# A change to a kernel

A Trainium2 kernel in raw Bass. Each change is traced through the code before it is run; then its result is given, and at the end why.

## The inputs

From the reference program:

~~~python
kernel_name = 'mk_conv_preact_d2_conv_nchw256_49dd4a'
_drawn_inputs = setup_inputs
def setup_inputs(seed: int = 0):
    np.random.seed(seed)
    _w = jnp.asarray
    def _rec_inputs():
        import jax
        import jax.numpy as jnp
        _gk = jax.random.key(seed)
        x = -0.0002023 + 1 * jax.random.normal(jax.random.fold_in(_gk, 1), (8, 256, 56, 56), jnp.float32)
        return x
    x = _rec_inputs()
    def _L0_conv_setup():
        import jax, jax.numpy as jnp
        import numpy as np
        KH, KW = (3, 3)
        PAD = 1
        STRIDE = 1
        IN_CH, OUT_CH = (256, 256)
        SPARSITY = 0.9
        key = jax.random.key(seed)
        kx, kw, km = jax.random.split(key, 3)
        x = jax.random.normal(kx, (8, IN_CH, 56, 56), dtype=jnp.float32)
        in_feats = IN_CH * KH * KW
        w_dense = jax.random.normal(kw, (OUT_CH, in_feats), dtype=jnp.float32) * 0.05
        mask = (jax.random.uniform(km, (OUT_CH, in_feats)) > SPARSITY).astype(jnp.float32)
        weight = w_dense * mask
        return {'x': x, 'weight': weight}
    _L0_conv_all = _L0_conv_setup()
    _L0_conv_in = {k: v for k, v in _L0_conv_all.items() if k in ('weight', )}
    del _L0_conv_all
    def _L1_conv_setup():
        import jax, jax.numpy as jnp
        from jax import lax
        import numpy as np
        WS = 4
        DIM = 8
        HEADS = 32
        TOT = 256
        CIN = 256
        COUT = 256
        NS = 1
        BN_EPS = 1e-05
        def _avg_pool5(x):
            s = lax.reduce_window(x, 0.0, lax.add, (1, 1, 5, 5), (1, 1, 1, 1), [(0, 0), (0, 0), (2, 2), (2, 2)])
            return s / 25.0
        key = jax.random.key(seed)
        k0, k1, k2 = jax.random.split(key, 3)
        B, H, W = (4, 192, 192)
        x = jax.random.normal(k0, (B, CIN, H, W), jnp.float32)
        qkv_w = jax.random.normal(k1, (3 * TOT, CIN), jnp.float32) * 0.02
        proj_w = jax.random.normal(k2, (COUT, TOT * (1 + NS)), jnp.float32) * 0.02
        bn_gamma = jnp.ones((COUT,), jnp.float32)
        bn_beta = jnp.zeros((COUT,), jnp.float32)
        bn_mean = jnp.zeros((COUT,), jnp.float32)
        bn_var = jnp.ones((COUT,), jnp.float32)
        return {'x': x, 'qkv_w': qkv_w, 'proj_w': proj_w, 'bn_gamma': bn_gamma, 'bn_beta': bn_beta, 'bn_mean': bn_mean, 'bn_var': bn_var}
    _L1_conv_all = _L1_conv_setup()
    _L1_conv_in = {k: v for k, v in _L1_conv_all.items() if k in ('qkv_w', 'proj_w', 'bn_gamma', 'bn_beta', 'bn_mean', 'bn_var', )}
    del _L1_conv_all
    return {
        "x": x,
        "L0_conv_weight": _L0_conv_in["weight"],
        "L1_conv_qkv_w": _L1_conv_in["qkv_w"],
        "L1_conv_proj_w": _L1_conv_in["proj_w"],
        "L1_conv_bn_gamma": _L1_conv_in["bn_gamma"],
        "L1_conv_bn_beta": _L1_conv_in["bn_beta"],
        "L1_conv_bn_mean": _L1_conv_in["bn_mean"],
        "L1_conv_bn_var": _L1_conv_in["bn_var"],
    }
def setup_inputs(seed=0):
    import zlib
    import numpy as np
    out = dict(_drawn_inputs(seed))
    spreads = {'L1_conv_bn_gamma': (1.0, 0.6),
     'L1_conv_bn_beta': (0.0, 0.1),
     'L1_conv_bn_mean': (0.0, 0.1),
     'L1_conv_bn_var': (1.0, 0.6)}
    factors = {}
    for name, (base, spread) in spreads.items():
        noise = np.random.default_rng([zlib.crc32(name.encode()), seed]).standard_normal(out[name].shape)
        drawn = base * np.exp(spread * noise) if base else spread * noise
        out[name] = jnp.asarray(drawn.astype(out[name].dtype))
    for name, factor in factors.items():
        out[name] = (out[name] * factor).astype(out[name].dtype)
    return out
~~~

## The kernel

This version passes the check below. Parts that the changes do not touch are left out, as marked.

~~~python
import numpy as np
import concourse.bass as bass
from concourse import mybir
from contextlib import ExitStack
F32 = mybir.dt.float32
F32R = mybir.dt.float32r
ALU = mybir.AluOpType
ACT = mybir.ActivationFunctionType
AXIS = mybir.AxisListType
B, C, H, W = 8, 256, 56, 56
P = 128
KT = C // P
MT = C // P
HW = H * W
TAPS = 3
PADW = W + 2
PRODUCTS = (1, 2, 0, 3)
FIRST_PRODUCTS = (0, 3, 1, 2)
TAP_SCALE = (1.0, 0.5, 0.5, 1.0)
PARTS = ((0, 0), (0, 1), (1, 0))
PAIRS = W // 2
CONV_H = 14
CONV_CHUNKS = H // CONV_H
CONV_IN = CONV_H + 2
CONV_N = CONV_H * PAIRS
CONV_D = KT * CONV_IN * PAIRS
CONV_STEPS = CONV_CHUNKS * len(PRODUCTS)
ALL_STEPS = B * CONV_STEPS
XP_STEPS = 2 * CONV_CHUNKS - 1
TAPS_K = KT * TAPS * C
WS = 4
TOK = WS * WS
WIN_PER_ROW = W // WS
ROWS = H // WS
ROW_TOK = WIN_PER_ROW * TOK
NWIN = 8
TT = NWIN * TOK
WINDOWS = ROWS * WIN_PER_ROW
TILES = -(-WINDOWS // NWIN)
CHUNKS = 7
CHUNK = HW // CHUNKS
FIRST_PARTS = ((0, 4), (4, CHUNKS))
DIM = 8
G = 2 * C // P
QUADS = P // 32
HEADS_Q = 32 // DIM
PLACES = 4
QW = HEADS_Q * (DIM + 1)
HEADS_B = G * HEADS_Q
SLOTS = NWIN + 1
GN_GROUP = C // 32
GN_EPS = 1e-5
BN_EPS = 1e-5
DEN_EPS = 1e-15
POOL_SCALE = 1.0 / 25.0
HEAD_ROWS = ROWS - 2
HEAD = HEAD_ROWS * ROW_TOK
DMA = 16
SET_UP = 5
WARM_GROUP_NORM, WARM_FIRST_TILE, WARM_TILE, WARM_START = 4, 16, 12, 22
CONSTS = 10
BANK_Q = 0
BANK_KV = 1
BANK_O = 2
BANK_A = 4
BANK_G = 2
BANK_IDLE = 3
BANK_C = ((4, 5), (6, 7))
def conv_bank(v, mt):
    c, kk = v // len(PRODUCTS) % CONV_CHUNKS, v % len(PRODUCTS)
    if v < CONV_STEPS:
        return BANK_C[kk % 2][mt]
    if (c, kk) == (0, len(PRODUCTS) - 1):
        return (BANK_O, BANK_Q)[mt]
    if (c, kk) == (1, 0):
        return (BANK_KV, BANK_C[0][1])[mt]
    return BANK_C[kk % 2][mt]
def product_of(v):
    return (FIRST_PRODUCTS if v < len(PRODUCTS) else PRODUCTS)[v % len(PRODUCTS)]
def tile_units(t):
    return 2 if (t + 1) * NWIN <= WINDOWS else 1
def parts_of_tile(t):
    first, end = t * NWIN, min((t + 1) * NWIN, WINDOWS)
    while first < end:
        row, col = divmod(first, WIN_PER_ROW)
        n = min(end - first, WIN_PER_ROW - col)
        yield row, col, n, first - t * NWIN
        first += n
STATS_AT = {(1 + (i + 1) // 4, (i + 1) % 4): i for i in range(CHUNKS)}
PAIRS_Q = -(-TILES // 2)
LOOPED = TILES - 5
FIRST_LOOPED = 1
SLOT_LEAD, SLOT_FIRST, SLOT_LOOP, SLOT_OUT = 160, 68, 80, (68, 44)
def gn0_of(img):
    return 2 * img - 1 if img else 0
def gn1_of(img):
    return 2 * img + 2 if img < B - 1 else 2 * img + 1
def build(nc, x, w_conv, w_q, w_kv, w_proj, bn, gavg, pool_m, ident, hmask, vinit, out):
    ctx = ExitStack()
    with ctx:
        def sb(name, shape, dtype=F32):
            return ctx.enter_context(nc.sbuf_tensor(name, shape, dtype))
        def sem(name):
            return ctx.enter_context(nc.semaphore(name))
        wc = sb("wc", [P, 2, 4, KT * TAPS, C], F32R)
        wq = sb("wq", [P, 2, KT, C], F32R)
        wkv = sb("wkv", [P, 2, KT, 2 * C], F32R)
        wp = sb("wp", [P, QUADS, C])
        bnp = sb("bnp", [P, 4, MT])
        gav = sb("gav", [P, P])
        poolm = sb("poolm", [TT, TT], F32R)
# ... lines 112 to 118 left out
        qmaskp = sb("qmaskp", [P, 2])
        xs = sb("xs", [P, 2, KT, HW])
        xp = sb("xp", [P, KT, CONV_IN, PADW])
        dp = sb("dp", [P, 2, 2, CONV_D], F32R)
        st0 = sb("st0", [P, KT, CHUNKS, 6])
        st1 = sb("st1", [P, KT, 2 * CONV_CHUNKS, 6])
        mv = sb("mv", [P, KT, 2])
        dev = sb("dev", [P, 8, KT])
# ... lines 127 to 138 left out
        qs = sb("qs", [P, G, 2, 2 * TT])
        kv_part = sb("kv_part", [TT, 2, 2 * C], F32R)
        kr = sb("kr", [TT, 2, 2 * C])
        ve = sb("ve", [TT, 2, PLACES, 2, C // DIM * (DIM + 1)])
# ... lines 143 to 148 left out
        ps = ctx.enter_context(nc.psum_tensor("ps", [P, 8, 512], F32))
# ... lines 150 to 152 left out
        wq_raw = at[:].rearrange("p q e n -> p (q e n)")[:, 0:KT * C].rearrange("p (k o) -> p k o", k=KT)
        wspace = xs[:, 1].rearrange("p k n -> p (k n)")
        wraw = wspace[:, 0:TAPS * TAPS_K].rearrange("p (a x o) -> p a x o", x=TAPS, o=C)
        wsum = wspace[:, TAPS * TAPS_K:(TAPS + 1) * TAPS_K].rearrange("p (a o) -> p a o", o=C)
        wouter = qs[:].rearrange("p m e n -> p (m e n)")[:, 0:TAPS_K].rearrange("p (a o) -> p a o", o=C)
        wprod = (wraw[:, :, 0, :], wsum, wraw[:, :, 1, :], wraw[:, :, 2, :])
        x_first_loaded = [[sem(f"x_first_loaded{kt}{i}") for i in range(len(FIRST_PARTS))] for kt in range(KT)]
        x_loaded = sem("x_loaded")
        x_tail_loaded = sem("x_tail_loaded")
# ... lines 162 to 176 left out
        kv_high = sem("kv_high")
        v_ready = sem("v_ready")
        vp_raw = sem("vp_raw")
        q_ready = sem("q_ready")
# ... lines 181 to 187 left out
        d_high = sem("d_high")
        root_ready = sem("root_ready")
        set_up = sem("set_up")
        conv_added = sem("conv_added")
        w_step = sem("w_step")
        w_ready = sem("w_ready")
        xp_ready = sem("xp_ready")
        d_ready = sem("d_ready")
        d_low = sem("d_low")
        gn_in = sem("gn_in")
        gn_step = sem("gn_step")
        gn_var = sem("gn_var")
        st0_done = sem("st0_done")
        st1_done = sem("st1_done")
        bn_ready = sem("bn_ready")
        bn_step = sem("bn_step")
        xh_ready = sem("xh_ready")
        xh_low = sem("xh_low")
        kv_low = sem("kv_low")
        att_w_low = sem("att_w_low")
        masked = sem("masked")
        den_ready = sem("den_ready")
        rcp_ready = sem("rcp_ready")
        ao_ready = sem("ao_ready")
        q_step = sem("q_step")
        qsum_ready = sem("qsum_ready")
        vp_ready = sem("vp_ready")
        out_ready = sem("out_ready")
        block = ctx.enter_context(nc.Block())
        def xs_row(img, mt, row):
            return xs[:, img % 2, mt, row * ROW_TOK:(row + 1) * ROW_TOK]
        def held(eng, value):
            return value if isinstance(value, int) else eng.to_reg(value)
        @block.sync
        def _(sp):
            def load_x(img, part):
                lo, hi, loaded = ((0, HEAD, x_loaded), (HEAD, HW, x_tail_loaded))[part]
                for kt in range(KT):
                    sp.dma_start(xs[:, img % 2, kt, lo:hi], x[img, kt * P:(kt + 1) * P, lo:hi]).then_inc(loaded, DMA)
            def store_row(b, row):
                t = ((row + 1) * WIN_PER_ROW - 1) // NWIN
                sp.wait_ge(out_ready, b * TILES + t + 1)
                for mt in range(MT):
                    sp.dma_start(out[b, mt * P:(mt + 1) * P, row * ROW_TOK:(row + 1) * ROW_TOK],
                                 xs_row(b, mt, row)).then_inc(stored, DMA)
            sp.dma_start(bnp[:], bn).then_inc(bn_loaded, DMA)
            for kt in range(KT):
                for i, (lo, hi) in enumerate(FIRST_PARTS):
                    sp.dma_start(xs[:, 0, kt, lo * CHUNK:hi * CHUNK],
                                 x[0, kt * P:(kt + 1) * P, lo * CHUNK:hi * CHUNK]).then_inc(x_first_loaded[kt][i], DMA)
            sp.dma_start(wraw[:, 0:TAPS], w_conv[:, 0:1]).then_inc(w_loaded, DMA)
# ... lines 239 to 245 left out
            sp.wait_ge(c_loaded, CONSTS * DMA)
            sp.wait_ge(w_ready, len(PRODUCTS))
            load_x(1, 0)
            load_x(1, 1)
            for b in range(B):
                for row in range(ROWS):
                    store_row(b, row)
                    if b + 2 < B and row in (HEAD_ROWS - 1, ROWS - 1):
                        sp.wait_ge(stored, (b * ROWS + row + 1) * (MT * DMA))
                        load_x(b + 2, int(row == ROWS - 1))
            sp.wait_ge(stored, B * MT * ROWS * DMA)
        @block.tensor
        def _(pe):
            def keep_warm(n, bank=BANK_IDLE):
                for _ in range(n):
                    nc.tensor.matmul(ps[:, bank, :], wkv[:, 0, 0, 0:P], wkv[:, 0, 0, :], start=True, stop=True)
            def at_slot(offset):
                pe.addr_align(bass.FETCH_BLOCK_INSTRUCTIONS, offset=offset, max_nops=0)
            def product(v, mt):
                kk = v % len(PRODUCTS)
                k = product_of(v)
                if v < len(PRODUCTS):
                    pe.wait_ge(w_ready, kk + 1)
                pe.wait_ge(d_low, v + 1)
                pe.wait_ge(conv_added, 2 * v + mt + 1)
                n = 0
                for part_w, part_d in PARTS:
                    for kt in range(KT):
                        for dy in range(TAPS):
                            d0 = (kt * CONV_IN + dy) * PAIRS
                            last = nc.tensor.matmul(
                                ps[:, conv_bank(v, mt), 0:CONV_N],
                                wc[:, part_w, k, kt * TAPS + dy, mt * P:(mt + 1) * P],
                                dp[:, kk % 2, part_d, d0:d0 + CONV_N],
                                start=(n == 0), stop=(n == len(PARTS) * KT * TAPS - 1))
                            n += 1
                last.then_inc(conv_done, 1)
            def group_sum(n, s):
                pe.wait_ge(gn_in, 2 * n + s + 1)
                src = mv[:, :, 0] if s == 0 else dev[:, 1, :]
                nc.tensor.matmul(ps[:, BANK_G, s * KT:(s + 1) * KT], gav[:], src,
                                 start=True, stop=True).then_inc(gsum_done, 1)
            def keys_values(n, e):
                pe.wait_ge(xh_low, n)
                for i, (part_w, part_x) in enumerate(PARTS):
                    for kt in range(KT):
                        last = nc.tensor.matmul(ps[0:TT, BANK_KV, :], xt[:, part_x, kt, e, :], wkv[:, part_w, kt, :],
                                                start=(i == 0 and kt == 0), stop=(i == len(PARTS) - 1 and kt == KT - 1))
                last.then_inc(kv_done, 1)
            def q_of_pair(tokens=2 * TT):
                for mt in range(MT):
                    for i, (part_w, part_x) in enumerate(PARTS):
                        for kt in range(KT):
                            last = nc.tensor.matmul(
                                ps[:, BANK_Q, mt * 2 * TT:mt * 2 * TT + tokens],
                                wq[:, part_w, kt, mt * P:(mt + 1) * P],
                                xt[:, part_x, kt, :, :].rearrange("p e t -> p (e t)")[:, 0:tokens],
                                start=(i == 0 and kt == 0), stop=(i == len(PARTS) - 1 and kt == KT - 1))
                last.then_inc(q_done, 1)
            def pooled(n):
                pe.wait_ge(kv_low, n)
                for part in range(2):
                    last = nc.tensor.matmul(ps[0:TT, BANK_KV, :], poolm[:], kv_part[:, part, :],
                                            start=(part == 0), stop=(part == 1))
                last.then_inc(pool_done, 1)
            def keys_times_values(h, e, units):
                for gg in range(2):
                    for r in range(units):
                        for q in range(QUADS):
                            k0 = h * C + gg * P + 32 * q
                            v0 = (gg * QUADS + q) * QW
                            last = nc.tensor.matmul(
                                ps[32 * q:32 * q + 32, BANK_A + 2 * h + r, gg * PLACES * QW:(gg + 1) * PLACES * QW],
                                kr[64 * r:64 * r + 64, e, k0:k0 + 32],
                                ve[64 * r:64 * r + 64, e, :, h, v0:v0 + QW], start=True, stop=True)
                last.then_inc(ktv_done, 1)
            def attend(e, units):
                for u in range(units):
                    for g in range(G):
                        for r in range(2):
                            for c in range(4):
                                w = 4 * u + c
                                k0 = ((g % 2) * PLACES + c) * QW
                                last = nc.tensor.matmul(
                                    ps[32 * c:32 * c + 32, BANK_O + r, (u * G + g) * QW:(u * G + g + 1) * QW],
                                    qs[64 * r:64 * r + 64, g, e, w * 32:w * 32 + 32],
                                    kvm[64 * r:64 * r + 64, g // 2, u, k0:k0 + QW],
                                    start=True, stop=True)
                last.then_inc(att_done, 1)
            def project(e, units, mts=range(MT)):
                n = units * TT // 2
                for mt in mts:
                    for q in range(QUADS):
                        last = nc.tensor.matmul(ps[:, BANK_Q, mt * TT:mt * TT + n],
                                                wp[:, q, mt * P:(mt + 1) * P], at[:, q, e, 0:n],
                                                start=(q == 0), stop=(q == QUADS - 1))
                if mt == MT - 1:
                    last.then_inc(proj_done, 1)
            def turn(units):
                for r in range(2):
                    for u in range(units):
                        last = nc.tensor.transpose(ps[:, BANK_O + r, u * P:(u + 1) * P],
                                                   ao[:, (2 * r + u) * P:(2 * r + u + 1) * P], idn[:])
                    last.then_inc(tr_done, 1)
            def tile(T, pair, e, s=None, v=None):
                def is_tile(d):
                    return s is None or 0 <= s + d < TILES
                def units(d):
                    return 2 if s is None else tile_units(s + d)
                n0, n1, n2, n3, n4 = [held(pe, T + d) for d in range(5)]
                masks, pairs = held(pe, T * 2 + 2), held(pe, pair + 1)
                half = None if v is None else {0: (v - 1, 1), TILES - 3: (v, 0), TILES - 2: (v, 1),
                                               TILES - 1: (v + 1, 0)}.get(s)
                if is_tile(2):
                    pe.wait_ge(xh_low, n3)
                    pe.wait_ge(vp_raw, n2)
                    keys_values(n3, e)
                if s == 0 and v is not None:
                    pe.wait_ge(conv_added, 2 * v + 3)
                pe.wait_ge(w_loaded, DMA)
                pe.wait_ge(masked, masks)
                pe.wait_ge(q_ready, n1)
                pe.wait_ge(qp_ready, n1)
                if is_tile(-1):
                    pe.wait_ge(at_ready, n0)
                attend(e, units(0))
                if is_tile(1):
                    pe.wait_ge(w_loaded, DMA)
                    pe.wait_ge(v_ready, n2)
                    keys_times_values(0, 1 - e, units(1))
                    pe.wait_ge(w_loaded, DMA)
                    pe.wait_ge(vp_ready, n2)
                    keys_times_values(1, 1 - e, units(1))
                if half and s == 0:
                    pe.wait_ge(qraw_ready, pairs - 1)
                    product(*half)
                if e == 0:
                    if is_tile(2) and s != 0:
                        if is_tile(3):
                            pe.wait_ge(xh_low, n4)
                        pe.wait_ge(y_ready, n0)
                        q_of_pair(2 * TT if is_tile(3) else TT // 2)
                elif is_tile(-1):
                    pe.wait_ge(qraw_ready, pairs)
                    if is_tile(-2):
                        pe.wait_ge(y_ready, n0)
                    project(1 - e, 2, (0,) if is_tile(2) else range(MT))
                if half and s == TILES - 1:
                    product(*half)
                pe.wait_ge(ao_ready, n1)
                turn(units(0))
                if half and s == TILES - 2:
                    pe.wait_ge(masked, masks)
                    product(*half)
                if is_tile(2):
                    pooled(n3)
                if e == 1 and is_tile(-1) and is_tile(2):
                    project(1 - e, 2, (1,))
                if s == 0:
                    if half:
                        pe.wait_ge(conv_added, 2 * v + 4)
                    pe.wait_ge(xh_low, n4)
                    pe.wait_ge(qraw_ready, pairs - 1)
                    q_of_pair()
                if e == 0 and is_tile(-1):
                    if is_tile(2):
                        pe.wait_ge(qraw_ready, pairs)
                    else:
                        pe.wait_ge(y_ready, n0)
                    project(1 - e, 2)
                if half and s == TILES - 3:
                    pe.wait_ge(vp_raw, n3)
                    product(*half)
            def first_keys_times_values(b):
                pe.wait_ge(w_loaded, DMA)
                pe.wait_ge(v_ready, b * TILES + 1)
                keys_times_values(0, 0, 2)
                pe.wait_ge(w_loaded, DMA)
                pe.wait_ge(vp_ready, b * TILES + 1)
                keys_times_values(1, 0, 2)
            def attention(b):
                t0 = b * TILES
                v = (b + 1) * CONV_STEPS + len(PRODUCTS) if b + 1 < B else None
                p0 = b * PAIRS_Q + 1
                if b + 1 == B:
                    first_keys_times_values(b)
                if b + 1 == B:
                    at_slot(SLOT_FIRST)
                for s in range(FIRST_LOOPED):
                    tile(t0 + s, p0 + s // 2, s % 2, s, v)
                at_slot(SLOT_LOOP)
                with pe.Fori(0, LOOPED // 2) as i:
                    for e in range(2):
                        tile(t0 + i * 2 + (FIRST_LOOPED + e), p0 + i + (FIRST_LOOPED + e) // 2, (FIRST_LOOPED + e) % 2)
                for s in range(FIRST_LOOPED + LOOPED, TILES):
                    if s - FIRST_LOOPED - LOOPED < len(SLOT_OUT):
                        at_slot(SLOT_OUT[s - FIRST_LOOPED - LOOPED])
                    tile(t0 + s, p0 + s // 2, s % 2, s, v)
            def last_tile(b):
                pe.wait_ge(at_ready, (b + 1) * TILES)
                pe.wait_ge(y_ready, (b + 1) * TILES)
                project(0, 1)
            def first_tile(b):
                pe.wait_ge(xh_low, b * TILES + 1)
                keys_values(b * TILES + 1, 0)
            def second_tile(b):
                pe.wait_ge(xh_low, b * TILES + 2)
                pe.wait_ge(y_ready, b * TILES + 1)
                q_of_pair()
                pe.wait_ge(vp_raw, b * TILES + 1)
                keys_values(b * TILES + 2, 1)
            def later_chunks(b):
                for c in range(1, CONV_CHUNKS):
                    for kk in range(len(PRODUCTS)):
                        v = b * CONV_STEPS + c * len(PRODUCTS) + kk
                        if b >= 1 and (c, kk) == (1, 0):
                            continue
                        if b >= 1 and (c, kk) == (1, 1):
                            product(v, 1)
                            last_tile(b - 1)
                            continue
                        product(v, 0)
                        if b + 1 < B and (c, kk) == (CONV_CHUNKS - 1, 1):
                            group_sum(gn0_of(b + 1), 1)
                        product(v, 1)
                        if b + 1 < B and (c, kk) == (CONV_CHUNKS - 1, 0):
                            group_sum(gn0_of(b + 1), 0)
            def first_chunk(b):
# ... lines 474 to 484 left out
                second_tile(b)
                at_slot(SLOT_LEAD)
                product(v + 3, 0)
                pooled(b * TILES + 2)
                pe.wait_ge(conv_added, 2 * (v + 3) + 4)
                first_keys_times_values(b)
            pe.wait_ge(gav_loaded, DMA)
            for s in range(2):
                group_sum(0, s)
            for _ in range(WARM_START):
                nc.tensor.matmul(ps[:, BANK_IDLE, 0:P], gav[:], gav[:], start=True, stop=True)
            for v in range(len(PRODUCTS)):
                for mt in range(MT):
                    product(v, mt)
# ... lines 499 to 519 left out
        def _(act):
            def root(n):
                act.wait_ge(gn_var, n + 1)
                nc.scalar.activation(dev[:, 3, :], dev[:, 2, :], ACT.Sqrt).then_inc(root_ready, 1)
            def taps_high(k, first=0, end=KT):
                a = slice(first * TAPS, end * TAPS)
                nc.scalar.activation(wc[:, 0, k, a], wprod[k][:, a], ACT.Copy,
                                     scale=TAP_SCALE[k]).then_inc(w_high, 1)
            def split(v):
                act.wait_ge(d_ready, v + 1)
                if v >= 2:
                    act.wait_ge(conv_done, 2 * v - 2)
                nc.scalar.copy(dp[:, v % 2, 0, :], dt[:, v % 2, :]).then_inc(d_high, 1)
            def split_tile(b, t):
                act.wait_ge(xh_ready, b * TILES + t + 1)
                if t >= 2:
                    act.wait_ge(kv_done, b * TILES + t - 1)
                    act.wait_ge(q_done, b * PAIRS_Q + t // 2)
                nc.scalar.copy(xt[:, 0, :, t % 2, :], xh[:, t % 2]).then_inc(xh_high, 1)
            def keys_values(b, t):
                act.wait_ge(kv_done, b * TILES + t + 1)
                if t >= 1:
                    act.wait_ge(pool_done, b * TILES + t)
                nc.scalar.copy(kv_part[:, 0, :], ps[0:TT, BANK_KV, :])
                if t >= 2:
                    act.wait_ge(ktv_done, 2 * (b * TILES + t) - 3)
                nc.scalar.activation(kr[:, t % 2, 0:C], ps[0:TT, BANK_KV, 0:C], ACT.Relu)
                for e in range(PLACES):
                    last = nc.scalar.activation(
                        ve[:, t % 2, e, 0].rearrange("p (n m) -> p n m", m=DIM + 1)[:, :, 0:DIM],
                        ps[0:TT, BANK_KV, C:2 * C].rearrange("p (n m) -> p n m", m=DIM),
                        ACT.Copy, scale=vmask[:, e:e + 1])
                last.then_inc(v_ready, 1)
            def pooled_keys_values(b, t):
                act.wait_ge(pool_done, b * TILES + t + 1)
                nc.scalar.activation(kr[:, t % 2, C:2 * C], ps[0:TT, BANK_KV, 0:C], ACT.Relu, scale=POOL_SCALE)
                if b or t:
                    act.wait_ge(vp_ready, b * TILES + t)
                nc.scalar.activation(vpraw[:], ps[0:TT, BANK_KV, C:2 * C], ACT.Copy, scale=POOL_SCALE).then_inc(vp_raw, 1)
            def q_of_pair(b, i):
                n = 2 * TT if 2 * i + 1 < TILES else TT // 2
                act.wait_ge(q_done, b * PAIRS_Q + i + 1)
                if i >= 1:
                    act.wait_ge(qsum_ready, b * PAIRS_Q + i)
                nc.scalar.copy(qraw[:].rearrange("p (m n) -> p m n", m=MT)[:, :, 0:n],
                               ps[:, BANK_Q, :].rearrange("p (m n) -> p m n", m=MT)[:, :, 0:n]).then_inc(qraw_ready, 1)
            def q_of_tile(b, t):
                act.wait_ge(qraw_ready, b * PAIRS_Q + t // 2 + 1)
                if t >= 2:
                    act.wait_ge(att_done, b * TILES + t - 1)
                n = tile_units(t) * TT // 2
                for a in range(2):
                    last = nc.scalar.activation(
                        qs[:, 0:MT, t % 2, 0:2 * n].rearrange("p m (w a t) -> p m w a t", a=2, t=TOK)[:, :, :, a, :],
                        qraw[:].rearrange("p (m e n) -> p m e n", m=MT, e=2)[:, :, t % 2, 0:n].rearrange(
                            "p m (w t) -> p m w t", t=TOK),
                        ACT.Relu, scale=qmask[:, a:a + 1])
                last.then_inc(q_ready, 1)
            def pooled_q(b, t):
                act.wait_ge(qsum_ready, b * PAIRS_Q + t // 2 + 1)
                if t >= 2:
                    act.wait_ge(att_done, b * TILES + t - 1)
                n = tile_units(t) * TT // 2
                for a in range(2):
                    last = nc.scalar.activation(
                        qs[:, MT:G, t % 2, 0:2 * n].rearrange("p m (w a t) -> p m w a t", a=2, t=TOK)[:, :, :, a, :],
                        qsum[:].rearrange("p (m e n) -> p m e n", m=MT, e=2)[:, :, t % 2, 0:n].rearrange(
                            "p m (w t) -> p m w t", t=TOK),
                        ACT.Relu, scale=qmaskp[:, a:a + 1])
                last.then_inc(qp_ready, 1)
            def batch_norm(b, t):
                n = tile_units(t) * TT // 2
                act.wait_ge(proj_done, b * TILES + t + 1)
                if t >= 2 or b and t == 0:
                    act.wait_ge(out_ready, b * TILES + t - min(t, 1))
                for mt in range(MT):
                    last = nc.scalar.activation(yb[:, t % 2, mt, 0:n], ps[:, BANK_Q, mt * TT:mt * TT + n],
                                                ACT.Identity, bias=bns[:, mt:mt + 1], scale=bni[:, mt:mt + 1])
                last.then_inc(y_ready, 1)
            def turned(b, t):
                n = tile_units(t)
                for r in range(2):
                    act.wait_ge(tr_done, 2 * (b * TILES + t) + r + 1)
                    last = nc.scalar.copy(
                        at[:, 2 * r:2 * r + 2, t % 2, 0:n * 64].rearrange("p a (w t) -> p w a t", t=TOK),
                        ps[:, BANK_O + r, 0:n * P].rearrange("p (w a t) -> p w a t", a=2, t=TOK))
                last.then_inc(at_ready, 1)
# ... lines 607 to 639 left out
            def later_chunks(b):
                for c in range(1, CONV_CHUNKS):
                    for kk in range(len(PRODUCTS)):
                        v = b * CONV_STEPS + c * len(PRODUCTS) + kk
                        if b + 1 < B and (c, kk) == (CONV_CHUNKS - 1, 1):
                            root(gn0_of(b + 1))
                        if v + 2 < ALL_STEPS:
                            split(v + 2)
                        if b >= 1 and (c, kk) == (1, 0):
                            batch_norm(b - 1, TILES - 1)
# ... lines 650 to 683 left out
            nc.scalar.copy(wkv[:, 0], wkv_raw)
            nc.scalar.copy(wq[:, 0], wq_raw).then_inc(att_w_high, 1)
            nc.scalar.copy(poolm[:], poolm_raw).then_inc(y_ready, 1)
            act.wait_ge(bn_step, 9)
            for v in range(2, len(PRODUCTS)):
# ... lines 689 to 708 left out
        def _(dve):
            def step(n, k, ins):
                ins.then_inc(gn_step, 1)
                dve.wait_ge(gn_step, 8 * n + k)
            def channel_stats(n, stats):
                for kt in range(KT):
                    last = nc.vector.bn_aggr(mv[:, kt, :], stats[:, kt, :, :].rearrange("p c s -> p (c s)"))
                last.then_inc(gn_in, 1)
            def group_means(n, dst):
                dve.wait_ge(gn_in, 2 * n + 1)
                dve.wait_ge(gsum_done, 2 * n + 1)
                step(n, 1, nc.vector.tensor_copy(dst[:, 0, :], ps[:, BANK_G, 0:KT]))
                step(n, 2, nc.vector.tensor_tensor(dev[:, 0, :], mv[:, :, 0], dst[:, 0, :], ALU.subtract))
                step(n, 3, nc.vector.tensor_tensor(dev[:, 7, :], dev[:, 0, :], dev[:, 0, :], ALU.mult))
                nc.vector.tensor_tensor(dev[:, 1, :], dev[:, 7, :], mv[:, :, 1], ALU.add).then_inc(gn_in, 1)
            def group_variances(n):
                dve.wait_ge(gsum_done, 2 * n + 2)
                nc.vector.tensor_scalar(dev[:, 2, :], ps[:, BANK_G, KT:2 * KT], GN_EPS, None,
                                        ALU.add).then_inc(gn_var, 1)
            def group_norm_end(n, dst):
                dve.wait_ge(gn_var, n + 1)
                dve.wait_ge(root_ready, n + 1)
                step(n, 4, nc.vector.reciprocal(dev[:, 4, :], dev[:, 3, :]))
                step(n, 5, nc.vector.tensor_tensor(dev[:, 5, :], dev[:, 4, :], dev[:, 2, :], ALU.mult))
                step(n, 6, nc.vector.tensor_tensor(dev[:, 6, :], dev[:, 5, :], dev[:, 3, :], ALU.add))
                step(n, 7, nc.vector.tensor_scalar(dev[:, 7, :], dev[:, 6, :], 0.5, None, ALU.mult))
                step(n, 8, nc.vector.reciprocal(dst[:, 1, :], dev[:, 7, :]))
            def stats_x(img, i):
                for kt in range(KT):
                    last = nc.vector.bn_stats(st0[:, kt, i, :], xs[:, img % 2, kt, i * CHUNK:(i + 1) * CHUNK])
                last.then_inc(st0_done, 1)
            def fill_xp(img, row, rows, to):
                for kt in range(KT):
                    last = nc.vector.tensor_scalar(
                        xp[:, kt, to:to + rows, 1:W + 1],
                        xs[:, img % 2, kt, row * W:(row + rows) * W].rearrange("p (y x) -> p y x", x=W),
                        gn0[:, 0, kt:kt + 1], gn0[:, 1, kt:kt + 1], ALU.subtract, ALU.mult)
                return last
            def xp_of_chunk(img, c):
                if img or c:
                    dve.wait_ge(d_ready, img * CONV_STEPS + c * len(PRODUCTS))
                if c == 0:
                    for col in (0, PADW - 1):
                        nc.vector.memset(xp[:, :, 1:CONV_IN, col], 0.0)
                    nc.vector.memset(xp[:, :, 0, :], 0.0)
                    fill_xp(img, 0, CONV_IN - 1, 1).then_inc(xp_ready, 1)
                else:
                    edge = int(c == CONV_CHUNKS - 1)
                    nc.vector.tensor_copy(xp[:, :, 0:2, :], xp[:, :, CONV_H:CONV_IN, :]).then_inc(xp_ready, 1)
                    dve.wait_ge(xp_ready, img * XP_STEPS + c * 2)
                    if edge:
                        nc.vector.memset(xp[:, :, CONV_IN - 1, :], 0.0)
                    fill_xp(img, c * CONV_H + 1, CONV_H - edge, 2).then_inc(xp_ready, 1)
            def product_inputs(v):
                if v >= ALL_STEPS:
                    return
                (img, c), kk = divmod(v // len(PRODUCTS), CONV_CHUNKS), v % len(PRODUCTS)
                if kk == 0:
                    xp_of_chunk(img, c)
                    dve.wait_ge(xp_ready, img * XP_STEPS + c * 2 + 1)
                if v >= 2:
                    dve.wait_ge(d_low, v - 1)
                d = [xp[:, :, :, j:j + W - 1:2].rearrange("p k y x -> p (k y) x") for j in range(4)]
                in0, in1, op = ((d[0], d[2], ALU.subtract), (d[1], d[2], ALU.add),
                                (d[2], d[1], ALU.subtract), (d[1], d[3], ALU.subtract))[product_of(v)]
                nc.vector.tensor_tensor(dt[:, v % 2, :].rearrange("p (y x) -> p y x", x=PAIRS),
                                        in0, in1, op).then_inc(d_ready, 1)
            def low_parts(v):
                if v >= ALL_STEPS:
                    return
                dve.wait_ge(d_high, v + 1)
                nc.vector.tensor_tensor(dp[:, v % 2, 1, :], dt[:, v % 2, :], dp[:, v % 2, 0, :].bitcast(F32),
                                        ALU.subtract).then_inc(d_low, 1)
            def add_product(v, mt):
                (img, c), kk = divmod(v // len(PRODUCTS), CONV_CHUNKS), v % len(PRODUCTS)
                k = product_of(v)
                dve.wait_ge(conv_done, 2 * v + mt + 1)
                if kk:
                    dve.wait_ge(conv_added, 2 * v + mt + 3)
                pair = xs[:, img % 2, mt, c * (CONV_H * W):(c + 1) * (CONV_H * W)].rearrange("p (n e) -> p n e", e=2)
                for e, op in {0: ((0, ALU.add),), 1: ((0, ALU.add), (1, ALU.add)),
                              2: ((0, ALU.add), (1, ALU.subtract)), 3: ((1, ALU.subtract),)}[k]:
                    last = nc.vector.tensor_tensor(pair[:, :, e], pair[:, :, e],
                                                   ps[:, conv_bank(v, mt), 0:CONV_N], op)
                last.then_inc(conv_added, 1)
                if kk == len(PRODUCTS) - 1:
                    dve.wait_ge(conv_added, 2 * v + mt + 5)
                    for half in range(2):
                        o = c * (CONV_H * W) + half * CONV_N
                        last = nc.vector.bn_stats(st1[:, mt, 2 * c + half, :], xs[:, img % 2, mt, o:o + CONV_N])
                    last.then_inc(st1_done, 1)
            def later_chunks(b):
                for c in range(1, CONV_CHUNKS):
                    for kk in range(len(PRODUCTS)):
                        v = b * CONV_STEPS + c * len(PRODUCTS) + kk
                        at = (c, kk) if b + 1 < B else None
                        if b == 0 or (c, kk) != (1, 0):
                            low_parts(v + 1)
                        if at == (CONV_CHUNKS - 1, 1):
                            group_means(gn0_of(b + 1), gn0)
                        if at == (CONV_CHUNKS - 1, 2):
                            group_norm_end(gn0_of(b + 1), gn0)
                        product_inputs(v + 2)
                        if at == (CONV_CHUNKS - 1, 0):
                            dve.wait_ge(st0_done, (b + 2) * CHUNKS)
                            channel_stats(gn0_of(b + 1), st0)
                        add_product(v, 0)
                        if at == (CONV_CHUNKS - 1, 1):
                            group_variances(gn0_of(b + 1))
                        add_product(v, 1)
                        if at in STATS_AT:
                            if STATS_AT[at] == 0:
                                dve.wait_ge(x_loaded, (b + 1) * (KT * DMA))
                            if STATS_AT[at] == CHUNKS - 1:
                                dve.wait_ge(x_tail_loaded, (b + 1) * (KT * DMA))
                            stats_x(b + 1, STATS_AT[at])
            def first_chunk(b):
                v = (b + 1) * CONV_STEPS
                n = gn1_of(b)
                dve.wait_ge(st1_done, (b + 1) * (CONV_CHUNKS * MT))
                channel_stats(n, st1)
                low_parts(v + 1)
                group_means(n, gn1)
                product_inputs(v + 2)
                add_product(v, 0)
                group_variances(n)
                add_product(v, 1)
                group_norm_end(n, gn1)
                normalize_tile(b, 0)
                low_parts(v + 2)
                tile_low(b, 0)
                normalize_tile(b, 1)
                product_inputs(v + 3)
                tile_low(b, 1)
                add_product(v + 1, 0)
                add_product(v + 1, 1)
                low_parts(v + 3)
                kv_low_part(b, 0)
                product_inputs(v + 4)
                add_product(v + 2, 0)
                normalize_tile(b, 2)
                add_product(v + 2, 1)
                low_parts(v + 4)
                tile_low(b, 2)
                kv_low_part(b, 1)
                product_inputs(v + 5)
                add_product(v + 3, 0)
                mask(b, 0, 0)
                mask(b, 0, 1)
            def normalize_tile(b, t):
                if t >= 2:
                    dve.wait_ge(xh_high, b * TILES + t - 1)
                for row, col, n, first in parts_of_tile(t):
                    for kt in range(KT):
                        last = nc.vector.tensor_scalar(
                            xh[:, t % 2, kt, first * TOK:(first + n) * TOK].rearrange("p (w r c) -> p w r c", r=WS, c=WS),
                            xs_row(b, kt, row).rearrange("p (r w c) -> p w r c", r=WS, c=WS)[:, col:col + n],
                            gn1[:, 0, kt:kt + 1], gn1[:, 1, kt:kt + 1], ALU.subtract, ALU.mult)
                last.then_inc(xh_ready, 1)
            def tile_low(b, t):
                dve.wait_ge(xh_high, b * TILES + t + 1)
                nc.vector.tensor_tensor(xt[:, 1, :, t % 2, :], xh[:, t % 2], xt[:, 0, :, t % 2, :].bitcast(F32),
                                        ALU.subtract).then_inc(xh_low, 1)
            def kv_low_part(b, t):
                dve.wait_ge(v_ready, b * TILES + t + 1)
                nc.vector.tensor_tensor(kv_part[:, 1, :], ps[0:TT, BANK_KV, :], kv_part[:, 0, :].bitcast(F32),
                                        ALU.subtract).then_inc(kv_low, 1)
            def weights(b, t):
                n = tile_units(t) * HEADS_B
                o = ps[0:TT, BANK_O:BANK_O + 2, 0:n * (DIM + 1)].rearrange("p r (h m) -> p r h m", m=DIM + 1)
                dve.wait_ge(att_done, b * TILES + t + 1)
                nc.vector.tensor_scalar(den[:, :, 0:n], o[:, :, :, DIM], DEN_EPS, None, ALU.add).then_inc(den_ready, 1)
                dve.wait_ge(den_ready, b * TILES + t + 1)
                nc.vector.reciprocal(rcp[:, :, 0:n], den[:, :, 0:n]).then_inc(rcp_ready, 1)
            def outputs(b, t):
                n = tile_units(t) * HEADS_B
                o = ps[0:TT, BANK_O:BANK_O + 2, 0:n * (DIM + 1)].rearrange("p r (h m) -> p r h m", m=DIM + 1)
                dve.wait_ge(rcp_ready, b * TILES + t + 1)
                if t >= 1:
                    dve.wait_ge(tr_done, 2 * (b * TILES + t))
                nc.vector.tensor_tensor(
                    ao[:].rearrange("p (r h m) -> p r h m", r=2, m=DIM)[:, :, 0:n, :], o[:, :, :, 0:DIM],
                    rcp[:, :, 0:n].unsqueeze(3).to_broadcast([TT, 2, n, DIM]),
                    ALU.mult).then_inc(ao_ready, 1)
            def mask(b, t, h):
                n = tile_units(t)
                dve.wait_ge(ktv_done, 2 * (b * TILES + t) + h + 1)
                nc.vector.tensor_tensor(
                    kvm[:, h, 0:n].rearrange("p r (g c) -> p r g c", g=2),
                    ps[:, BANK_A + 2 * h:BANK_A + 2 * h + n, 0:2 * PLACES * QW].rearrange("p r (g c) -> p r g c", g=2),
                    hm4[:].unsqueeze(1).unsqueeze(1).to_broadcast([P, n, 2, PLACES * QW]),
                    ALU.mult).then_inc(masked, 1)
            def attention(b):
                normalize_tile(b, 3)
                tile_low(b, 3)
                v = (b + 1) * CONV_STEPS + len(PRODUCTS)
                for s in range(TILES):
                    weights(b, s)
                    outputs(b, s)
                    if s == 2 and b + 1 < B:
                        low_parts(v + 1)
                    if s + 2 < TILES:
                        kv_low_part(b, s + 2)
                    if s + 1 < TILES:
                        mask(b, s + 1, 0)
                        mask(b, s + 1, 1)
                    if s == 0 and b + 1 < B:
                        add_product(v - 1, 1)
                    if s + 4 < TILES:
# ... lines 918 to 925 left out
            dve.wait_ge(bn_loaded, DMA)
            nc.vector.tensor_scalar(bnt[:, 0, :], bnp[:, 3, :], BN_EPS, None, ALU.add).then_inc(bn_step, 1)
            dve.wait_ge(bn_step, 1)
            dve.wait_ge(bn_ready, 1)
# ... lines 930 to 934 left out
            dve.wait_ge(bn_step, 4)
            nc.vector.tensor_scalar(bnt[:, 5, :], bnt[:, 4, :], 0.5, None, ALU.mult).then_inc(bn_step, 1)
            dve.wait_ge(bn_step, 5)
            nc.vector.reciprocal(bnt[:, 2, :], bnt[:, 5, :]).then_inc(bn_step, 1)
# ... lines 939 to 944 left out
            for k in range(4):
                nc.vector.memset(dev[:, k, :], 0.0).then_inc(conv_added, 1)
            def w_do(n, ins):
                ins.then_inc(w_step, 1)
                dve.wait_ge(w_step, n)
            def taps_low(k, first=0, end=KT):
                a = slice(first * TAPS, end * TAPS)
                dve.wait_ge(w_high, {0: 2 * end - 1, 3: 4, 1: 5, 2: 6}[k])
                last = nc.vector.scalar_tensor_tensor(wc[:, 1, k, a], wprod[k][:, a], TAP_SCALE[k],
                                                      wc[:, 0, k, a].bitcast(F32), ALU.mult, ALU.subtract)
                if end == KT:
                    last.then_inc(w_ready, 1)
# ... lines 957 to 962 left out
            dve.wait_ge(st0_done, CHUNKS)
            dve.wait_ge(conv_added, 4)
            channel_stats(0, st0)
            taps_low(0, 0, 1)
# ... lines 967 to 1014 left out
            for b in range(B):
# ... lines 1016 to 1018 left out
                else:
                    dve.wait_ge(st1_done, B * (CONV_CHUNKS * MT))
                    channel_stats(gn1_of(b), st1)
                    group_means(gn1_of(b), gn1)
# ... lines 1023 to 1065 left out
            def spread_pooled(b, t):
                pool.wait_ge(vp_raw, b * TILES + t + 1)
                if b == 0 and t == 0:
                    pool.wait_ge(set_up, SET_UP)
                nc.gpsimd.tensor_tensor(
                    ve[:, t % 2, :, 1].rearrange("p e (n m) -> p e n m", m=DIM + 1)[:, :, :, 0:DIM],
                    vpraw[:].rearrange("p (n m) -> p n m", m=DIM).unsqueeze(1).to_broadcast([TT, PLACES, C // DIM, DIM]),
                    vmask[:].unsqueeze(2).unsqueeze(3).to_broadcast([TT, PLACES, C // DIM, DIM]),
                    ALU.mult).then_inc(vp_ready, 1)
            def add_tile(b, t):
                pool.wait_ge(y_ready, b * TILES + t + 2)
                for row, col, n, first in parts_of_tile(t):
                    for mt in range(MT):
                        xrow = xs_row(b, mt, row).rearrange("p (r w c) -> p w r c", r=WS, c=WS)[:, col:col + n]
                        last = nc.gpsimd.tensor_tensor(
                            xrow, yb[:, t % 2, mt, first * TOK:(first + n) * TOK].rearrange("p (w r c) -> p w r c", r=WS, c=WS),
                            xrow, ALU.add)
                last.then_inc(out_ready, 1)
# ... lines 1084 to 1096 left out
def kernel(x, L0_conv_weight, L1_conv_qkv_w, L1_conv_proj_w, L1_conv_bn_gamma, L1_conv_bn_beta,
# ... lines 1098 to 1100 left out
    def channels_first(w, split):
        return np.ascontiguousarray(w.reshape((split, P) + w.shape[1:]).swapaxes(0, 1))
# ... lines 1103 to 1124 left out
    args = [nc.dram_tensor(n, a.shape, F32, kind="ExternalInput").ap() for n, a in arrays.items()]
    out = nc.dram_tensor("out", (B, C, H, W), F32, kind="ExternalOutput").ap()
# ... lines 1127 to 1130 left out
~~~

## The check

Each version is built for the chip and then run in the instruction-level simulator with its race detector on. The run must end, and the outputs must be finite and agree with the reference within bounds. A version can fail by a data race, a semaphore race, a deadlock, NaN or inf, wrong values, a read of memory that it has not written, or a refusal by the build. The simulator fills memory that was never written with NaN and refuses most reads of bytes that still belong to an earlier tile.

## Change 1, to the kernel above

~~~diff
--- before.py
+++ after.py
@@ -90,7 +90,7 @@
 PAIRS_Q = -(-TILES // 2)
 LOOPED = TILES - 5
 FIRST_LOOPED = 1
-SLOT_LEAD, SLOT_FIRST, SLOT_LOOP, SLOT_OUT = 160, 68, 80, (68, 44)
+SLOT_LEAD, SLOT_FIRST, SLOT_HALF, SLOT_LOOP, SLOT_OUT = 160, 68, 7, 80, (68, 44)
 def gn0_of(img):
     return 2 * img - 1 if img else 0
 def gn1_of(img):
@@ -203,6 +203,7 @@
         bn_step = sem("bn_step")
         xh_ready = sem("xh_ready")
         xh_low = sem("xh_low")
+        kv_part_high = sem("kv_part_high")
         kv_low = sem("kv_low")
         att_w_low = sem("att_w_low")
         masked = sem("masked")
@@ -303,6 +304,7 @@
                                 start=(i == 0 and kt == 0), stop=(i == len(PARTS) - 1 and kt == KT - 1))
                 last.then_inc(q_done, 1)
             def pooled(n):
+                pe.wait_ge(v_ready, n)
                 pe.wait_ge(kv_low, n)
                 for part in range(2):
                     last = nc.tensor.matmul(ps[0:TT, BANK_KV, :], poolm[:], kv_part[:, part, :],
@@ -377,6 +379,7 @@
                     pe.wait_ge(vp_ready, n2)
                     keys_times_values(1, 1 - e, units(1))
                 if half and s == 0:
+                    at_slot(SLOT_HALF)
                     pe.wait_ge(qraw_ready, pairs - 1)
                     product(*half)
                 if e == 0:
@@ -433,7 +436,8 @@
                     at_slot(SLOT_FIRST)
                 for s in range(FIRST_LOOPED):
                     tile(t0 + s, p0 + s // 2, s % 2, s, v)
-                at_slot(SLOT_LOOP)
+                if v is None:
+                    at_slot(SLOT_LOOP)
                 with pe.Fori(0, LOOPED // 2) as i:
                     for e in range(2):
                         tile(t0 + i * 2 + (FIRST_LOOPED + e), p0 + i + (FIRST_LOOPED + e) // 2, (FIRST_LOOPED + e) % 2)
@@ -540,7 +544,7 @@
                 act.wait_ge(kv_done, b * TILES + t + 1)
                 if t >= 1:
                     act.wait_ge(pool_done, b * TILES + t)
-                nc.scalar.copy(kv_part[:, 0, :], ps[0:TT, BANK_KV, :])
+                nc.scalar.copy(kv_part[:, 0, :], ps[0:TT, BANK_KV, :]).then_inc(kv_part_high, 1)
                 if t >= 2:
                     act.wait_ge(ktv_done, 2 * (b * TILES + t) - 3)
                 nc.scalar.activation(kr[:, t % 2, 0:C], ps[0:TT, BANK_KV, 0:C], ACT.Relu)
@@ -791,12 +795,15 @@
                     last = nc.vector.tensor_tensor(pair[:, :, e], pair[:, :, e],
                                                    ps[:, conv_bank(v, mt), 0:CONV_N], op)
                 last.then_inc(conv_added, 1)
-                if kk == len(PRODUCTS) - 1:
-                    dve.wait_ge(conv_added, 2 * v + mt + 5)
-                    for half in range(2):
-                        o = c * (CONV_H * W) + half * CONV_N
-                        last = nc.vector.bn_stats(st1[:, mt, 2 * c + half, :], xs[:, img % 2, mt, o:o + CONV_N])
-                    last.then_inc(st1_done, 1)
+                if kk == len(PRODUCTS) - 1 and not (c == 0 and mt == 0 and img):
+                    row_stats(v, mt)
+            def row_stats(v, mt):
+                img, c = divmod(v // len(PRODUCTS), CONV_CHUNKS)
+                dve.wait_ge(conv_added, 2 * v + mt + 5)
+                for half in range(2):
+                    o = c * (CONV_H * W) + half * CONV_N
+                    last = nc.vector.bn_stats(st1[:, mt, 2 * c + half, :], xs[:, img % 2, mt, o:o + CONV_N])
+                last.then_inc(st1_done, 1)
             def later_chunks(b):
                 for c in range(1, CONV_CHUNKS):
                     for kk in range(len(PRODUCTS)):
@@ -851,10 +858,11 @@
                 low_parts(v + 4)
                 tile_low(b, 2)
                 kv_low_part(b, 1)
-                product_inputs(v + 5)
                 add_product(v + 3, 0)
                 mask(b, 0, 0)
                 mask(b, 0, 1)
+                row_stats(v + 3, 0)
+                product_inputs(v + 5)
             def normalize_tile(b, t):
                 if t >= 2:
                     dve.wait_ge(xh_high, b * TILES + t - 1)
@@ -870,7 +878,7 @@
                 nc.vector.tensor_tensor(xt[:, 1, :, t % 2, :], xh[:, t % 2], xt[:, 0, :, t % 2, :].bitcast(F32),
                                         ALU.subtract).then_inc(xh_low, 1)
             def kv_low_part(b, t):
-                dve.wait_ge(v_ready, b * TILES + t + 1)
+                dve.wait_ge(kv_part_high, b * TILES + t + 1)
                 nc.vector.tensor_tensor(kv_part[:, 1, :], ps[0:TT, BANK_KV, :], kv_part[:, 0, :].bitcast(F32),
                                         ALU.subtract).then_inc(kv_low, 1)
             def weights(b, t):
~~~

### Trace

1. The hunks, in order.
- Constants: adds `SLOT_HALF = 7`, a PE alignment offset.
- New semaphore `kv_part_high`.
- PE `pooled(n)`: adds `pe.wait_ge(v_ready, n)` before the matmuls that overwrite bank 1 (`BANK_KV`).
- PE `tile`: `at_slot(SLOT_HALF)` at `s == 0` when `half` is set.
- PE `attention`: `at_slot(SLOT_LOOP)` only when `v is None`.
- ACT `keys_values`: the copy into `kv_part[:, 0, :]` increments `kv_part_high`.
- DVE `add_product`: statistics split out as `row_stats`, skipped for `c == 0, mt == 0, img >= 1`; touches `st1`, `xs`, `conv_added`, `st1_done`.
- DVE `first_chunk`: `row_stats(v + 3, 0)` and `product_inputs(v + 5)` now follow the two `mask` calls; touches `dt`, `xp`, `d_low`, `d_ready`.
- DVE `kv_low_part`: waits on `kv_part_high` instead of `v_ready`; reads bank 1 and `kv_part[:, 0]`, writes `kv_part[:, 1]`.

2. Counts of `kv_part_high`. `WINDOWS = 14 * 14 = 196`, `TILES = 25`. ACT increments once per `keys_values(b, t)`, and DVE waits for `b * 25 + t + 1`: 1 at (0, 0), 86 at (3, 10), 200 at (7, 24). `v_ready` has the same count, also once per call. One engine increments by 1, on the copy itself, so the value names that copy's completion. The read of `kv_part[:, 0, :]` is ordered after its write. The read of bank 1 is ordered after the PE write, since the copy follows `act.wait_ge(kv_done, b * TILES + t + 1)`.

3. Who reads bank 1 after `kv_done`? In ACT's `keys_values` there are six instructions:
- the copy of `ps[0:TT, BANK_KV, :]`, which now increments `kv_part_high`;
- the Relu of `ps[0:TT, BANK_KV, 0:C]` into `kr`;
- four activations (`PLACES = 4`) of `ps[0:TT, BANK_KV, C:2 * C]` into `ve`, the last with `then_inc(v_ready, 1)`.
DVE reads `ps[0:TT, BANK_KV, :]` in `kv_low_part`. `TT = 8 * 16 = 128`, so both engines cover all four quadrants of bank 1.

4. Is the DVE read kept apart from the five later ACT reads? Before the change the line was `dve.wait_ge(v_ready, b * TILES + t + 1)`, met only by the last ACT reader. Now the wait inside `kv_low_part` is met after the first of six. Another wait on the DVE queue would have to stand in. The call sites:
- `first_chunk`, `kv_low_part(b, 0)`: preceded by `low_parts(v + 3)` (`d_high >= v + 4`), `add_product(v + 1, 1)` (`conv_done`, `conv_added`) and `tile_low(b, 1)` (`xh_high`). None names `v_ready`. Whether `split(v + 3)` or `split_tile(b, 1)` sits after `keys_values(b, 0)` on ACT is in lines left out.
- `attention`, `kv_low_part(b, s + 2)`: preceded by `weights(b, s)` and `outputs(b, s)`, which wait on `att_done`, `den_ready`, `rcp_ready`, `tr_done`.

5. Middle trip by hand: b = 0, s = 5, T = 5, so n0 = 5, n1 = 6, n2 = 7, n3 = 8.
- PE runs `keys_values(8, e)`, making `kv_done = 8`, then `attend`, making `att_done = 6`.
- ACT `keys_values(0, 7)` waits `kv_done >= 8` and `pool_done >= 7`, copies, and makes `kv_part_high = 8`. It then waits `ktv_done >= 2 * 7 - 3 = 11` and issues five more reads of bank 1, ending with `v_ready = 8`.
- DVE waits `att_done >= 6`, `rcp_ready >= 6`, `tr_done >= 10`, then `kv_part_high >= 8`, and reads bank 1.
Does `att_done >= 6` imply `v_ready >= 8`? `attend` sits behind `masked >= 12`, `q_ready >= 6`, `qp_ready >= 6` and `at_ready >= 5`. The PE wait on `v_ready` in this tile is `n2 = 7`, and it comes after `attend`. The new wait `v_ready >= 8` is in `pooled(8)`, which also waits `kv_low >= 8` before its matmuls, so PE's next increment, `pool_done`, comes after the DVE read and the new wait orders nothing for it. `at_ready >= 5` comes from `turned(0, 4)`, and `tr_done >= 10` from the previous tile's `turn`. The `q_ready` and `qp_ready` values cannot come from behind `keys_values(0, 7)` in a way that helps without seeing ACT's `attention` order, which is left out. On the printed lines the only edge from ACT's `keys_values(0, 7)` to the DVE read is the one after the first copy.

6. What that overlap is. Both sides only read. The Trainium skill, "PSUM — Partial Sum Buffer", states that two different engines on one bank and quadrant at once collide, a ScalarE read against a VectorE read included and whether or not the columns overlap, and that the guard is by bank and quadrant. DVE reads 512 columns as soon as the copy completes, exactly while ACT moves on to the Relu of columns 0:256 of the same bank. The last trip has the same shape: (7, 24), wait 200, called at s = 22. This is an unordered pair on bank 1, a bank conflict.

7. The PE overwrite in `pooled`. With `kv_low` no longer implying `v_ready`, the matmul into bank 1 needs its own edge from the ACT readers. `pe.wait_ge(v_ready, n)` supplies it: n = 8 above matches `v_ready = 8`. The write against read side is closed; only the reader pair of step 6 lost its edge. The next ACT write of `kv_part[:, 0]` waits `pool_done >= b * TILES + t`, which follows `kv_low`.

8. `row_stats(v + 3, 0)`. For b = 0, v = 16, so the call has v = 19: img 1, c 0. It waits `conv_added >= 2 * 19 + 0 + 5 = 43`. Four memsets plus adds numbered 0 to 38 give 4 + 39 = 43, reached by `add_product(19, 0)` just before. `st1_done` still gets 8 per image, since the skipped call is replaced once for img 1 to 7 if `first_chunk` runs for b = 0 to 6. `st1` was read by `channel_stats` at the head of `first_chunk`, followed by `dve.wait_ge(gn_in, 2 * n + 1)`.

9. `product_inputs(v + 5)` moved later. For v + 5 = 21, kk = 1, so `xp` is not refilled; it waits `d_low >= 20`, made by `low_parts(19)`. Can the delay of `d_ready = 22` close a cycle? The masks need `ktv_done`, from `first_keys_times_values` behind `conv_added >= 2 * 19 + 4 = 42`, already met, and `v_ready`, `vp_ready`. A cycle needs ACT's `split(21)` ahead of those producers; that order is left out. `low_parts(21)` is not called until s == 2.

10. The `at_slot` changes use `max_nops=0` alignment on the PE stream and touch no data. The Trainium skill does not say what the builder does with an offset that is not met, so no finding is drawn from them.

11. Weighing. Counts, the `pooled` overwrite and the moved statistics close on printed lines. The alignment offsets and ACT's order are unseen and carry some risk of a refusal or a hang. The one fault shown by printed lines is the DVE read of bank 1 in `kv_low_part`, released by the first ACT copy while five ACT reads of that bank remain, with no ordering wait on any tile. The forecast is a PSUM bank conflict reported as a data race, at the first `kv_low_part`; the remaining chance of a pass rests on two readers being let through.

Verdict before the run: it fails with a data race (chance of passing: 22 in 100).

### Result

The version failed with a data race.

~~~text
PsumBankConflict: PSUM bank conflict (core 0): DVE READ(ps) and the earlier Activation READ(ps) both use PSUM bank 1, partitions 0-31, and nothing orders them: the earlier instruction is Activation instruction #41 and engine DVE is only synchronized with Activation instructions through #36.
Prior Instruction I-13583 : ACT Activation out=[dt.float32@ve_set+1728:[[4608, 128], [9, 32], [1, 8]]] in=[dt.float32@ps_set+768:[[4096, 128], [1, 256]], 0, dt.float32@vmask_set+3:[[4, 128], [1, 1]], 0] func=ActivationFunctionType.Copy  update:S[v_ready]++1
Current Instruction I-21184 : DVE TensorTensor wait:S[kv_part_high]>=1 out=[dt.float32r@kv_part_set+512:[[1024, 128], [1, 512]]] in=[dt.float32@ps_set+512:[[4096, 128], [1, 512]], dt.float32@kv_part_set:[[1024, 128], [1, 512]]] op=AluOpType.subtract  update:S[kv_low]++1
~~~

## Trying a fix

Steps 4 to 6 found it: `kv_part_high>=1` covers Activation only through #36, the copy, while #41, the last `ve` read, still uses bank 1. `kv_low_part` must also wait for `v_ready`, which #41 increments; all its calls share that line.

~~~diff
--- before.py
+++ after.py
@@ -880,4 +880,5 @@
             def kv_low_part(b, t):
                 dve.wait_ge(kv_part_high, b * TILES + t + 1)
+                dve.wait_ge(v_ready, b * TILES + t + 1)
                 nc.vector.tensor_tensor(kv_part[:, 1, :], ps[0:TT, BANK_KV, :], kv_part[:, 0, :].bitcast(F32),
                                         ALU.subtract).then_inc(kv_low, 1)
~~~

The count `b * TILES + t + 1` names the last ACT reader of bank 1, from 1 to 200, so every call is ordered. The kernel before the change waited there too, so the wait alone adds no known cycle. A second fault may still show: `product_inputs(v + 5)` now follows the masks, and ACT's order is left out. `row_stats` counts close, so a pass is likely. Chance of passing: 89 in 100.

The patched version passed the check.

The pass confirms that waiting for `v_ready` orders the pair, and no second fault showed; the patched version was not run on a chip. The patch cures the fault: VectorE starts after the last ScalarE read in `keys_values`. The try's "last ACT reader of bank 1" holds only within that function: `pooled_keys_values` reads the bank later, behind `pool_done`, which follows `kv_low`. It gives up the early start that `kv_part_high` was to allow, leaving that wait and `pe.wait_ge(v_ready, n)` in `pooled` redundant. No other hunk was tested alone.

## Why change 1 failed

The rule comes from the Trainium skill, "PSUM — Partial Sum Buffer": two engines on one bank and quadrant at once collide, reads against reads included. The same reads stand in the kernel before the change, where `dve.wait_ge(v_ready, b * TILES + t + 1)` protected them.

By that page a chip would be harmed whenever the reads overlap, with `PSUM_COLLISION`, status 1004 and mostly wrong data for the readers; not run on a chip.

The trace in hindsight. Steps 3 and 6 decided it, and they hold. The message names the first `kv_low_part`, as forecast. Step 4's list of call sites leaves out `kv_low_part(b, 1)` in `first_chunk`.

Steps 4, 5 and 9 rested on ScalarE's order in left-out lines, and step 10 on unknown builder behaviour. The message settles step 4 for the first call, where no other wait stood in, and step 11's doubt: two readers are not let through. Step 11's "on any tile" goes further than the message, which shows neither the middle trip of step 5 nor the last trip named in step 6.

The patched version keeps the `at_slot` changes, `row_stats` and the later `product_inputs(v + 5)`, so the doubts of steps 8 to 10 close for the build and the simulator.

To carry over. When a wait is moved to an earlier increment of the producing engine, list every later instruction of that engine that touches the same PSUM bank and quadrant. An access to it by another engine must be ordered against those too, even when both sides only read.
